# A change to a kernel

A Trainium2 kernel in Tile for eight cores. Each change is traced through the code before it is run; then its result is given, and at the end why.

## The inputs

From the reference program:

~~~python
kernel_name = 'mk_pixart_seq_d1_seqx_r4_846424'
~~~

The reference program's inputs, by name, type and shape, before any split over the cores:

~~~text
x: bfloat16 [32, 256, 256]
cond_1024: bfloat16 [32, 256]
ctx_1024: bfloat16 [32, 256, 256]
L0_xcond_W_mod: bfloat16 [256, 1536]
L0_xcond_b_mod: bfloat16 [1536]
L0_xcond_W_qkv: bfloat16 [256, 768]
L0_xcond_b_qkv: bfloat16 [768]
L0_xcond_W_proj: bfloat16 [256, 256]
L0_xcond_b_proj: bfloat16 [256]
L0_xcond_W_qc: bfloat16 [256, 256]
L0_xcond_b_qc: bfloat16 [256]
L0_xcond_W_kvc: bfloat16 [256, 512]
L0_xcond_b_kvc: bfloat16 [512]
L0_xcond_W_cproj: bfloat16 [256, 256]
L0_xcond_b_cproj: bfloat16 [256]
L0_xcond_W_mlp1: bfloat16 [256, 1024]
L0_xcond_b_mlp1: bfloat16 [1024]
L0_xcond_W_mlp2: bfloat16 [1024, 256]
L0_xcond_b_mlp2: bfloat16 [256]
~~~

## The kernel

This version passes the check below. Lines that stand in the diff are not repeated here, as marked.

~~~python
import numpy as np
from concourse import bass, mybir
from concourse.kernels.custom_comms.mesh import tile_mesh_allgather_device
BF = mybir.dt.bfloat16
F32 = mybir.dt.float32
ACT = mybir.ActivationFunctionType
ALU = mybir.AluOpType
ET = mybir.EngineType
LN_EPS = 1e-6
NB = 4
EXP_SET = "natural_log_exp_and_others"
GELU_SET = "gelu_apprx_tanh_and_others"
P = "L0_xcond_"
def input_shard_spec():
    s = ("core_a", "core_b", "hbm")
    return {"x": (s, None, None), "ctx_1024": (s, None, None), "cond_1024": (s, None)}
class Kern:
    def __init__(self, tc, ins, outs):
        self.tc, self.nc, self.ins, self.out = tc, tc.nc, ins, outs[0]
    def w(self, name):
        return self.ins[P + name]
    def load_w(self, eng, name, cols=None):
        src = self.w(name)
        K, N = src.shape
        k = K // 128
        t = self.const.tile([128, k, N], BF, name="sb_" + name)
        eng.dma_start(out=t[:], in_=src.rearrange("(k p) n -> p k n", p=128))
        return t
    def setup(self):
# ... lines 30 to 114 stand in the diff
        ps = self.ps.tile([128, 512], F32, name="pmod", tag="ot")
# ... lines 116 to 126 stand in the diff
        nc = self.nc
# ... lines 128 to 161 stand in the diff
        st = wk.tile([128, 2, 6], F32, name="st", tag="st", bufs=6)
        mv = wk.tile([128, 2, 2], F32, name="mv", tag="mv", bufs=6)
        for t in range(2):
# ... lines 165 to 184 stand in the diff
        ps = self.ps.tile([128, 2, 256], BF, name="pT", tag="ot")
        for f in range(2):
            for t in range(2):
                nc.tensor.transpose(ps[:, f, t * 128:(t + 1) * 128], src[:, t, f * 128:(f + 1) * 128], self.ident[:])
        o = self.wk.tile([128, 2, 256], BF, name=name, tag=name, bufs=bufs)
        if mod is None:
            nc.vector.tensor_copy(out=o[:], in_=ps[:])
        else:
            m = self.mod[mod]
            for f in range(2):
# ... lines 195 to 213 stand in the diff
            for k in range(2):
                nc.tensor.matmul(ps[:, m * 256:(m + 1) * 256], lhsT=W[:, k, col0 + m * 128:col0 + (m + 1) * 128], rhs=src[:, k, :],
                                 start=k == 0, stop=k == 1)
        kz = self.wk.tile([128, 2, 512], BF, name="kz", tag="kz" + key[0], bufs=2 if key[0] == "s" else 4)
        for par in range(2):
            nc.vector.tensor_scalar(out=kz[:, par, :], in0=ps[:], scalar1=self.mask[:, par:par + 1], scalar2=None, op0=ALU.mult)
        self.kz[key] = kz
    def v_proj(self, key, src, W, col0):
        nc = self.nc
        ps = self.ps.tile([128, 2, 256], F32, name="pv", tag="ot")
        for t in range(2):
            for k in range(2):
                nc.tensor.matmul(ps[:, t, :], lhsT=src[:, k, t * 128:(t + 1) * 128], rhs=W[:, k, col0:col0 + 256],
                                 start=k == 0, stop=k == 1)
        nc.vector.tensor_copy(out=self.vx[key][:, :, :, 0:16], in_=ps[:].rearrange("p t (h d) -> p t h d", d=16))
    def head_id(self, i):
# ... lines 230 to 249 stand in the diff
        o = self.ps.tile([128, 2, 8, 17], F32, name="po", tag="ot")
        for i in range(8 * f, 8 * f + 8):
            _, par, j = self.head_id(i)
            hl = 2 * j + par
            pt = self.pt.pop((key, i))
            for t in range(2):
                for kb in range(2):
                    nc.tensor.matmul(o[:, t, hl, :], lhsT=pt[:, kb * 256 + t * 128:kb * 256 + t * 128 + 128],
                                     rhs=self.vx[key][:, kb, f * 8 + hl, :], start=kb == 0, stop=kb == 1)
        r = self.R[:, (0 if a == "s" else NB) + b, f]
# ... lines 260 to 268 stand in the diff
        W = self.Wpg[b] if a == "s" else self.Wcproj
        src = self.T["at" + a, b]
# ... lines 271 to 468 stand in the diff
    with tc.sbuf_pool(name="const", bufs=1) as const, tc.sbuf_pool(name="wk", bufs=2) as wk:
        K.const, K.wk = const, wk
        with tc.psum_pool(name="psc", bufs=5) as psc, tc.psum_pool(name="ps", bufs=3) as ps:
            K.psc, K.ps = psc, ps
            K.run()
        every = const.tile([128, 8, NB * 512], BF, name="every")
        tile_mesh_allgather_device(tc, every[:], K.y[:].rearrange("p b t h -> p (b t h)"), "R p f -> S p R f",
                                   replica_groups=[list(range(8))])
        ov = outs[0].rearrange("(r b) (t p) h -> p r b t h", r=8, p=128)
        for r in range(8):
            nc.sync.dma_start(out=ov[:, r], in_=every[:, r, :].rearrange("p (b t h) -> p b t h", b=NB, t=2))
~~~

## The check

Each version is built for the chip and then run in the instruction-level simulator with its race detector on. The run must end, and the outputs must be finite and agree with the reference within bounds. A version can fail by a data race, a semaphore race, a deadlock, NaN or inf, wrong values, a read of memory that it has not written, or a refusal by the build. The simulator fills memory that was never written with NaN and refuses most reads of bytes that still belong to an earlier tile. Tile gives a tile its slot at its first write; tiles of one tag take their slots in the order in which the code first writes them, while other ready work may be reordered; a deadlock over slots is found when the kernel is built.

## Change 1, to the kernel above

~~~diff
--- before.py
+++ after.py
@@ -30,85 +30,106 @@
         nc, tc, ins = self.nc, self.tc, self.ins
         c = self.const
         nc.scalar.preload_act_table_set(EXP_SET)
-        self.x = [c.tile([128, 2, 256], BF, name=f"x{b}") for b in range(NB)]
-        self.ctx = [c.tile([128, 2, 256], BF, name=f"c{b}") for b in range(NB)]
-        def ldx(eng, t, src, b):
-            eng.dma_start(out=t[b][:], in_=src[b].rearrange("(t p) h -> p t h", p=128))
-        ldx(nc.sync, self.x, ins["x"], 0)
-        cT = c.tile([128, 2, NB], BF, name="cT")
-        for k in range(2):
-            nc.scalar.dma_start(out=cT[:, k, :], in_=ins["cond_1024"][:, k * 128:(k + 1) * 128].rearrange("b p -> p b"))
-        wmod = self.w("W_mod")
-        self.Wmod = c.tile([128, 2, 1536], BF, name="Wmod")
-        nc.sync.dma_start(out=self.Wmod[:, :, 0:512], in_=wmod[:, 0:512].rearrange("(k p) n -> p k n", p=128))
-        rows = c.tile([128, 128], BF, name="brows")
-        nc.gpsimd.memset(rows[:], 0.0)
-        off = 0
-        self.bcol = {}
-        for n, lo, hi in (("b_mod", 0, 1536), ("b_qkv", 0, 256), ("b_qkv", 512, 768), ("b_qc", 0, 256),
-                          ("b_kvc", 256, 512), ("b_mlp1", 0, 1024)):
-            nb = (hi - lo) // 128
-            nc.scalar.dma_start(out=rows[off:off + nb, :], in_=self.w(n)[lo:hi].rearrange("(r c) -> r c", c=128))
-            self.bcol[(n, lo)] = off
-            off += nb
-        nc.sync.dma_start(out=(t := c.tile([128, 2, 768], BF, name="Wqkv"))[:],
-                          in_=self.w("W_qkv").rearrange("(k p) n -> p k n", p=128))
-        self.Wqkv = t
-        ldx(nc.sync, self.ctx, ins["ctx_1024"], 0)
-        for b in range(1, NB):
-            ldx(nc.sync, self.x, ins["x"], b)
-        nc.sync.dma_start(out=self.Wmod[:, :, 512:1536], in_=wmod[:, 512:1536].rearrange("(k p) n -> p k n", p=128))
-        self.Wproj = self.load_w(nc.sync, "W_proj")
-        self.Wkvc = self.load_w(nc.sync, "W_kvc")
-        self.Wqc = self.load_w(nc.sync, "W_qc")
-        for b in range(1, NB):
-            ldx(nc.sync, self.ctx, ins["ctx_1024"], b)
-        bc = {}
-        for n, lo in (("b_proj", 0), ("b_cproj", 0), ("b_mlp2", 0), ("b_mod", 512), ("b_mod", 1280)):
-            t = c.tile([128, 256], BF, name=f"bc_{n}{lo}")
-            nc.gpsimd.dma_start(out=t[:], in_=self.w(n)[lo:lo + 256].partition_broadcast(128))
-            bc[(n, lo)] = t
-        self.bc = bc
-        self.Wcproj = self.load_w(nc.sync, "W_cproj")
-        self.W1 = self.load_w(nc.sync, "W_mlp1")
-        self.W2 = self.load_w(nc.sync, "W_mlp2")
-        idf = c.tile([128, 128], BF, name="ident")
-        nc.vector.memset(idf[:], 1.0)
-        nc.gpsimd.affine_select(out=idf[:], in_=idf[:], pattern=[[-1, 128]], compare_op=ALU.is_equal, fill=0.0, base=0,
-                                channel_multiplier=1)
-        self.ident = idf
+        self.ident = c.tile([128, 128], BF, name="ident")
+        nc.gpsimd.memset(self.ident[:], 1.0)
+        nc.gpsimd.affine_select(out=self.ident[:], in_=self.ident[:], pattern=[[-1, 128]], compare_op=ALU.is_equal, fill=0.0,
+                                base=0, channel_multiplier=1)
+        self.warm = c.tile([128, 512], BF, name="warm")
+        nc.vector.memset(self.warm[:], 0.0)
+        self.mhalf = c.tile([128, 2], F32, name="mhalf")
+        nc.vector.memset(self.mhalf[:], -0.5)
+        self.ones = c.tile([1, 256], BF, name="ones")
+        nc.vector.memset(self.ones[:], 1.0)
         mk = c.tile([128, 4, 2, 16], BF, name="mk_src")
         nc.vector.memset(mk[:], 0.0)
         nc.vector.memset(mk[:, :, 0, :], 1.0)
-        prod = c.tile([128, 128], F32, name="mk_prod")
-        nc.vector.tensor_tensor(out=prod[:], in0=idf[:], in1=mk[:].rearrange("p a b c -> p (a b c)"), op=ALU.mult)
-        self.mask = c.tile([128, 2], F32, name="mask")
-        nc.vector.reduce_sum(out=self.mask[:, 0:1], in_=prod[:], axis=mybir.AxisListType.X)
-        nc.vector.tensor_scalar(out=self.mask[:, 1:2], in0=self.mask[:, 0:1], scalar1=-1.0, scalar2=1.0, op0=ALU.mult, op1=ALU.add)
-        self.epsc = c.tile([128, 1], F32, name="epsc")
-        nc.vector.memset(self.epsc[:], LN_EPS)
-        e = c.tile([128, 2, NB], F32, name="sl_e")
-        nc.scalar.activation(out=e[:], in_=cT[:], func=ACT.Exp, scale=-1.0)
-        nc.vector.tensor_scalar(out=e[:], in0=e[:], scalar1=1.0, scalar2=None, op0=ALU.add)
-        nc.vector.reciprocal(out=e[:], in_=e[:])
-        self.scT = c.tile([128, 2, NB], BF, name="scT")
-        nc.vector.tensor_tensor(out=self.scT[:], in0=cT[:], in1=e[:], op=ALU.mult)
+        self.mk = mk
+        x, ctx, wmod = ins["x"], ins["ctx_1024"], self.w("W_mod")
+        x0 = c.tile([128, 1, 2, 256], BF, name="x0")
+        xr = c.tile([128, NB - 1, 2, 256], BF, name="xr")
+        c0 = c.tile([128, 1, 2, 256], BF, name="c0")
+        cr = c.tile([128, NB - 1, 2, 256], BF, name="cr")
+        self.x = [x0[:, 0]] + [xr[:, b] for b in range(NB - 1)]
+        self.ctx = [c0[:, 0]] + [cr[:, b] for b in range(NB - 1)]
+        def tok(src, lo, hi):
+            return src[lo:hi].rearrange("b (t p) h -> p b t h", p=128)
+        nc.sync.dma_start(out=x0[:], in_=tok(x, 0, 1))
+        self.cond = c.tile([2 * NB, 128], BF, name="cond")
+        nc.scalar.dma_start(out=self.cond[:], in_=ins["cond_1024"].rearrange("b (k c) -> (b k) c", c=128))
+        self.Wmod = c.tile([128, 2, 1536], BF, name="Wmod")
+        nc.sync.dma_start(out=self.Wmod[:, :, 0:512], in_=wmod[:, 0:512].rearrange("(k p) n -> p k n", p=128))
+        self.rowsA = c.tile([12, 128], BF, name="rowsA")
+        nc.scalar.dma_start(out=self.rowsA[:], in_=self.w("b_mod").rearrange("(r c) -> r c", c=128))
+        self.Wqkv = self.load_w(nc.sync, "W_qkv")
+        self.brow = {}
+        def row(eng, n, lo, hi):
+            t = c.tile([1, hi - lo], BF, name=f"row_{n}{lo}")
+            eng.dma_start(out=t[:], in_=self.w(n)[lo:hi].unsqueeze(0))
+            self.brow[n, lo] = t
+        row(nc.scalar, "b_qkv", 0, 256)
+        nc.sync.dma_start(out=xr[:], in_=tok(x, 1, NB))
+        nc.sync.dma_start(out=self.Wmod[:, :, 512:1536], in_=wmod[:, 512:1536].rearrange("(k p) n -> p k n", p=128))
+        self.rowsB = c.tile([12, 128], BF, name="rowsB")
+        row(nc.sync, "b_mod", 512, 768)
+        row(nc.sync, "b_proj", 0, 256)
+        nc.sync.dma_start(out=self.rowsB[0:2, :], in_=self.w("b_qkv")[512:768].rearrange("(r c) -> r c", c=128))
+        nc.sync.dma_start(out=self.rowsB[2:4, :], in_=self.w("b_kvc")[256:512].rearrange("(r c) -> r c", c=128))
+        nc.sync.dma_start(out=self.rowsB[4:12, :], in_=self.w("b_mlp1").rearrange("(r c) -> r c", c=128))
+        self.Wproj = self.load_w(nc.sync, "W_proj")
+        row(nc.sync, "b_qc", 0, 256)
+        self.Wqc = self.load_w(nc.sync, "W_qc")
+        nc.sync.dma_start(out=c0[:], in_=tok(ctx, 0, 1))
+        self.Wkvc = self.load_w(nc.sync, "W_kvc")
+        self.Wcproj = self.load_w(nc.sync, "W_cproj")
+        row(nc.sync, "b_cproj", 0, 256)
+        nc.sync.dma_start(out=cr[:], in_=tok(ctx, 1, NB))
+        row(nc.sync, "b_mod", 1280, 1536)
+        row(nc.sync, "b_mlp2", 0, 256)
+        self.W1 = self.load_w(nc.sync, "W_mlp1")
+        self.W2 = self.load_w(nc.sync, "W_mlp2")
         self.vx = {}
-        for a in ("s", "c"):
-            for b in range(NB):
+        for b in range(NB):
+            for a in ("s", "c"):
                 t = c.tile([128, 2, 16, 17], BF, name=f"vx{a}{b}")
                 nc.gpsimd.memset(t[:, :, :, 16:17], 1.0)
                 self.vx[a, b] = t
         self.R = c.tile([128, 2 * NB, 2, 2, 8], F32, name="Rall")
-        self.bT = c.tile([128, 40], F32, name="bT")
-        self.bTb = c.tile([128, 40], BF, name="bTb")
-        self.rows, self.nrows = rows, off
+    def masks(self):
+        nc, c = self.nc, self.const
+        prod = c.tile([128, 128], F32, name="mk_prod")
+        nc.vector.tensor_tensor(out=prod[:], in0=self.ident[:], in1=self.mk[:].rearrange("p a b c -> p (a b c)"), op=ALU.mult)
+        self.mask = c.tile([128, 2], F32, name="mask")
+        nc.vector.reduce_sum(out=self.mask[:, 0:1], in_=prod[:], axis=mybir.AxisListType.X)
+        nc.vector.tensor_scalar(out=self.mask[:, 1:2], in0=self.mask[:, 0:1], scalar1=-1.0, scalar2=1.0, op0=ALU.mult, op1=ALU.add)
+        self.sel = c.tile([NB, NB, 128], BF, name="sel")
+        nc.vector.tensor_copy(out=self.sel[:], in_=self.ident[0:NB, 0:NB].unsqueeze(2).to_broadcast([NB, NB, 128]))
+    def warm_up(self, n):
+        ps = self.ps.tile([128, 512], F32, name="pw", tag="ot")
+        for _ in range(n):
+            self.nc.tensor.matmul(ps[:], lhsT=self.warm[:, 0:128], rhs=self.warm[:], start=True, stop=True)
+    def silu(self):
+        nc, c = self.nc, self.const
+        e = c.tile([2 * NB, 128], F32, name="sl_e")
+        nc.scalar.activation(out=e[:], in_=self.cond[:], func=ACT.Exp, scale=-1.0)
+        nc.vector.tensor_scalar(out=e[:], in0=e[:], scalar1=1.0, scalar2=None, op0=ALU.add)
+        nc.vector.reciprocal(out=e[:], in_=e[:])
+        s = c.tile([2 * NB, 128], BF, name="sl_s")
+        nc.vector.tensor_tensor(out=s[:], in0=self.cond[:], in1=e[:], op=ALU.mult)
+        ps = self.ps.tile([128, 2, 256], BF, name="psl", tag="ot")
+        nc.tensor.transpose(ps[:, 0, 0:2 * NB], s[:], self.ident[0:2 * NB, 0:2 * NB])
+        nc.tensor.transpose(ps[:, 0, 16:28], self.rowsA[:], self.ident[0:12, 0:12])
+        self.scT = c.tile([128, NB, 2], BF, name="scT")
+        nc.vector.tensor_copy(out=self.scT[:], in_=ps[:, 0, 0:2 * NB].rearrange("p (b k) -> p b k", k=2))
+        self.bA = c.tile([128, 12], F32, name="bA")
+        nc.vector.tensor_copy(out=self.bA[:], in_=ps[:, 0, 16:28])
     def bias_T(self):
-        nc = self.nc
+        nc, c = self.nc, self.const
         ps = self.ps.tile([128, 2, 256], BF, name="pbT", tag="ot")
-        nc.tensor.transpose(ps[:, 0, 0:128], self.rows[:], self.ident[:])
-        nc.vector.tensor_copy(out=self.bT[:, 0:self.nrows], in_=ps[:, 0, 0:self.nrows])
-        nc.vector.tensor_copy(out=self.bTb[:, 0:self.nrows], in_=ps[:, 0, 0:self.nrows])
+        nc.tensor.transpose(ps[:, 0, 0:12], self.rowsB[:], self.ident[0:12, 0:12])
+        self.b1 = c.tile([128, 8], F32, name="b1")
+        self.bv = c.tile([128, 4], BF, name="bv")
+        nc.vector.tensor_copy(out=self.bv[:], in_=ps[:, 0, 0:4])
+        nc.vector.tensor_copy(out=self.b1[:], in_=ps[:, 0, 4:12])
     def mod_cols(self, which):
         nc, c = self.nc, self.const
         base = 0 if which == 0 else 768
@@ -116,11 +137,11 @@
         for i in range(4):
             for k in range(2):
                 nc.tensor.matmul(ps[:, i * NB:(i + 1) * NB], lhsT=self.Wmod[:, k, base + i * 128: base + (i + 1) * 128],
-                                 rhs=self.scT[:, k, :], start=k == 0, stop=k == 1)
+                                 rhs=self.scT[:, :, k], start=k == 0, stop=k == 1)
         t = c.tile([128, 4, NB], F32, name=f"mod{which}")
-        o = self.bcol["b_mod", 0] + base // 128
+        o = base // 128
         nc.vector.tensor_tensor(out=t[:], in0=ps[:, 0:4 * NB].rearrange("p (i b) -> p i b", b=NB),
-                                in1=self.bT[:, o:o + 4].unsqueeze(2).to_broadcast([128, 4, NB]), op=ALU.add)
+                                in1=self.bA[:, o:o + 4].unsqueeze(2).to_broadcast([128, 4, NB]), op=ALU.add)
         nc.vector.tensor_scalar(out=t[:, 2:4, :], in0=t[:, 2:4, :], scalar1=1.0, scalar2=None, op0=ALU.add)
         self.mod[which] = t
     def gate_bc(self, which, b):
@@ -128,34 +149,36 @@
         lo = 512 if which == 0 else 1280
         ps = self.ps.tile([128, 512], F32, name="pg", tag="ot")
         for k in range(2):
-            nc.tensor.matmul(ps[:, 0:256], lhsT=self.scT[:, k, b:b + 1].to_broadcast([128, 128]), rhs=self.Wmod[:, k, lo:lo + 256],
-                             start=k == 0, stop=k == 1)
-        t = self.const.tile([128, 256], BF if which == 0 else F32, name=f"gate{which}_{b}")
-        nc.vector.tensor_tensor(out=t[:], in0=ps[:, 0:256], in1=self.bc["b_mod", lo][:], op=ALU.add)
-        self.gate[which, b] = t
+            nc.tensor.matmul(ps[:, 0:256], lhsT=self.scT[:, b, k:k + 1].to_broadcast([128, 128]), rhs=self.Wmod[:, k, lo:lo + 256],
+                             start=k == 0, stop=False)
+        nc.tensor.matmul(ps[:, 0:256], lhsT=self.ones[:, 0:128], rhs=self.brow["b_mod", lo][:], start=False, stop=True)
         if which == 0:
             wg = self.const.tile([128, 2, 256], BF, name=f"Wpg{b}")
-            nc.vector.tensor_tensor(out=wg[:], in0=self.Wproj[:], in1=t[:].unsqueeze(1).to_broadcast([128, 2, 256]), op=ALU.mult)
+            nc.vector.tensor_tensor(out=wg[:], in0=self.Wproj[:], in1=ps[:, 0:256].unsqueeze(1).to_broadcast([128, 2, 256]), op=ALU.mult)
             self.Wpg[b] = wg
-            ba = self.const.tile([128, 256], F32, name=f"ba{b}")
-            nc.gpsimd.tensor_tensor(out=ba[:], in0=self.beff["s"][:], in1=t[:], op=ALU.mult)
-            xb = self.const.tile([128, 2, 256], F32, name=f"xb{b}")
-            nc.gpsimd.tensor_tensor(out=xb[:], in0=self.x[b][:], in1=ba[:].unsqueeze(1).to_broadcast([128, 2, 256]), op=ALU.add)
-            self.xb[b] = xb
         else:
-            bm = self.const.tile([128, 256], F32, name=f"bm{b}")
-            nc.gpsimd.tensor_tensor(out=bm[:], in0=self.bc["b_mlp2", 0][:], in1=t[:], op=ALU.mult)
-            self.bm[b] = bm
+            t = self.const.tile([128, 256], F32, name=f"gate{b}")
+            nc.vector.tensor_copy(out=t[:], in_=ps[:, 0:256])
+            self.gate[b] = t
     def beff_row(self, a):
-        nc = self.nc
-        col = self.bcol[("b_qkv", 512) if a == "s" else ("b_kvc", 256)]
-        W = self.Wproj if a == "s" else self.Wcproj
+        nc, c = self.nc, self.const
+        W, n, col = (self.Wproj, NB, 0) if a == "s" else (self.Wcproj, 1, 2)
         ps = self.ps.tile([128, 512], F32, name="pbe", tag="ot")
         for k in range(2):
-            nc.tensor.matmul(ps[:, 0:256], lhsT=self.bTb[:, col + k:col + k + 1].to_broadcast([128, 128]), rhs=W[:, k, :],
-                             start=k == 0, stop=k == 1)
-        t = self.const.tile([128, 256], F32, name=f"beff{a}")
-        nc.vector.tensor_tensor(out=t[:], in0=ps[:, 0:256], in1=self.bc["b_proj" if a == "s" else "b_cproj", 0][:], op=ALU.add)
+            nc.tensor.matmul(ps[0:n, 0:256], lhsT=self.bv[:, col + k:col + k + 1].to_broadcast([128, n]), rhs=W[:, k, :],
+                             start=k == 0, stop=False)
+        nc.tensor.matmul(ps[0:n, 0:256], lhsT=self.ones[:, 0:n], rhs=self.brow["b_proj" if a == "s" else "b_cproj", 0][:],
+                         start=False, stop=True)
+        t = c.tile([n, 256], BF, name=f"beff{a}")
+        if a == "s":
+            for k in range(2):
+                nc.tensor.matmul(ps[0:n, 256:512], lhsT=self.scT[:, :, k], rhs=self.Wmod[:, k, 512:768], start=k == 0, stop=False)
+            nc.tensor.matmul(ps[0:n, 256:512], lhsT=self.ones[:, 0:n], rhs=self.brow["b_mod", 512][:], start=False, stop=True)
+            g = c.tile([n, 256], F32, name="gateS")
+            nc.vector.tensor_copy(out=g[:], in_=ps[0:n, 256:512])
+            nc.vector.tensor_tensor(out=t[:], in0=ps[0:n, 0:256], in1=g[:], op=ALU.mult)
+        else:
+            nc.vector.tensor_copy(out=t[:], in_=ps[0:n, 0:256])
         self.beff[a] = t
     def ln_stats(self, src, key):
         nc, wk = self.nc, self.wk
@@ -165,20 +188,18 @@
             nc.vector.bn_stats(out=st[:, t, :], in_=src[:, t, :])
         for t in range(2):
             nc.vector.bn_aggr(out=mv[:, t, :], in_=st[:, t, :])
-        nm = wk.tile([128, 2], F32, name="nm", tag="nm", bufs=6)
-        nc.vector.tensor_scalar(out=nm[:], in0=mv[:, :, 0], scalar1=-1.0, scalar2=None, op0=ALU.mult)
-        self.lnst[key] = (mv, nm)
+        self.lnst[key] = mv
     def ln_apply(self, src, key, eng=None):
         nc, wk = self.nc, self.wk
-        mv, nm = self.lnst[key]
+        mv = self.lnst[key]
         rs = wk.tile([128, 2], F32, name="rs", tag="rs", bufs=6)
-        nc.scalar.activation(out=rs[:], in_=mv[:, :, 1], func=ACT.Ln, bias=self.epsc[:])
-        nc.scalar.activation(out=rs[:], in_=rs[:], func=ACT.Exp, scale=-0.5)
-        xn = wk.tile([128, 2, 256], BF, name="xn", tag="xn", bufs=4)
+        nc.gpsimd.tensor_scalar(out=rs[:], in0=mv[:, :, 1], scalar1=LN_EPS, scalar2=None, op0=ALU.add)
+        nc.gpsimd.tensor_tensor(out=rs[:], in0=rs[:], in1=self.mhalf[:], op=ALU.pow)
+        xn = wk.tile([128, 2, 256], BF, name="xn", tag="xn", bufs=6)
         eng = eng or nc.gpsimd
         for t in range(2):
-            eng.tensor_scalar(out=xn[:, t, :], in0=src[:, t, :], scalar1=nm[:, t:t + 1], scalar2=rs[:, t:t + 1],
-                              op0=ALU.add, op1=ALU.mult)
+            eng.tensor_scalar(out=xn[:, t, :], in0=src[:, t, :], scalar1=mv[:, t, 0:1], scalar2=rs[:, t:t + 1],
+                              op0=ALU.subtract, op1=ALU.mult)
         self.xn[key] = xn
     def transpose_to(self, key, src, name, mod=None, b=None, bufs=3):
         nc = self.nc
@@ -195,19 +216,18 @@
                 nc.vector.tensor_scalar(out=o[:, f, :], in0=ps[:, f, :], scalar1=m[:, 2 + f, b:b + 1], scalar2=m[:, f, b:b + 1],
                                         op0=ALU.mult, op1=ALU.add)
         self.T[key] = o
-    def q_proj(self, key, src, W, col0, bcol):
+    def q_proj(self, key, src, W, col0, brow):
         nc = self.nc
         ps = self.ps.tile([128, 512], F32, name="pq", tag="ot")
         for m in range(2):
             for k in range(2):
                 nc.tensor.matmul(ps[:, m * 256:(m + 1) * 256], lhsT=W[:, k, col0 + m * 128:col0 + (m + 1) * 128], rhs=src[:, k, :],
-                                 start=k == 0, stop=k == 1)
+                                 start=k == 0, stop=False)
+            nc.tensor.matmul(ps[:, m * 256:(m + 1) * 256], lhsT=brow[:, m * 128:(m + 1) * 128], rhs=self.ones[:], start=False, stop=True)
         q = self.wk.tile([128, 2, 256], BF, name="qT", tag="qT", bufs=3)
-        for m in range(2):
-            nc.vector.tensor_scalar(out=q[:, m, :], in0=ps[:, m * 256:(m + 1) * 256], scalar1=self.bT[:, bcol + m:bcol + m + 1],
-                                    scalar2=None, op0=ALU.add)
+        nc.vector.tensor_copy(out=q[:], in_=ps[:].rearrange("p (f n) -> p f n", f=2))
         self.q[key] = q
-    def k_proj(self, key, src, W, col0, fast=False):
+    def k_proj(self, key, src, W, col0):
         nc = self.nc
         ps = self.ps.tile([128, 512], F32, name="pk", tag="ot")
         for m in range(2):
@@ -230,20 +250,27 @@
         f, r = divmod(i, 8)
         par, j = divmod(r, 4)
         return f, par, j
-    def scores(self, key, heads):
+    def scores(self, key, i0, widths):
         nc = self.nc
         q, kz = self.q[key], self.kz[key]
-        pss = {i: self.psc.tile([128, 512], F32, name="sc", tag="sc") for i in heads}
+        tiles, where, i = [], {}, i0
+        for w in widths:
+            ps = self.psc.tile([128, w, 512], F32, name="sc", tag=f"sc{w}", bufs=2 if w == 2 else 1)
+            tiles.append((ps, i, w))
+            for n in range(w):
+                where[i] = ps[:, n]
+                i += 1
         for kb in range(2):
-            for i in heads:
+            for i in where:
                 f, par, j = self.head_id(i)
-                nc.tensor.matmul(pss[i][:, kb * 256:(kb + 1) * 256],
+                nc.tensor.matmul(where[i][:, kb * 256:(kb + 1) * 256],
                                  lhsT=kz[32 * j:32 * j + 32, par, f * 256 + kb * 128:f * 256 + kb * 128 + 128],
                                  rhs=q[32 * j:32 * j + 32, f, :], start=True, stop=True)
-        for i in heads:
-            pt = self.wk.tile([128, 512], BF, name="pt", tag="pt", bufs=20)
-            nc.scalar.activation(out=pt[:], in_=pss[i][:], func=ACT.Exp, scale=0.25)
-            self.pt[key, i] = pt
+        for ps, i, w in tiles:
+            pt = self.wk.tile([128, w, 512], BF, name="pt", tag=f"pt{w}", bufs=10 if w == 2 else 8)
+            nc.scalar.activation(out=pt[:], in_=ps[:], func=ACT.Exp, scale=0.25)
+            for n in range(w):
+                self.pt[key, i + n] = pt[:, n]
     def av(self, key, f):
         nc = self.nc
         a, b = key
@@ -260,9 +287,8 @@
         nc.vector.reciprocal(out=r, in_=o[:, :, :, 16])
         if f == 0:
             self.at[key] = self.wk.tile([128, 2, 256], BF, name="at", tag="at", bufs=3)
-        for t in range(2):
-            nc.vector.tensor_tensor(out=self.at[key][:, t, f * 128:(f + 1) * 128].rearrange("p (h d) -> p h d", d=16),
-                                    in0=o[:, t, :, 0:16], in1=r[:, t, :].unsqueeze(2).to_broadcast([128, 8, 16]), op=ALU.mult)
+        nc.vector.tensor_tensor(out=self.at[key][:, :, f * 128:(f + 1) * 128].rearrange("p t (h d) -> p t h d", d=16),
+                                in0=o[:, :, :, 0:16], in1=r.unsqueeze(3).to_broadcast([128, 2, 8, 16]), op=ALU.mult)
     def proj(self, key, nm):
         nc = self.nc
         a, b = key
@@ -271,198 +297,208 @@
         ps = self.ps.tile([128, 2, 256], F32, name="pp", tag="ot")
         for t in range(2):
             for k in range(2):
-                nc.tensor.matmul(ps[:, t, :], lhsT=src[:, k, t * 128:(t + 1) * 128], rhs=W[:, k, :], start=k == 0, stop=k == 1)
-        res = self.xb[b] if a == "s" else self.x1p[b]
-        o = self.wk.tile([128, 2, 256], F32, name=nm, tag=nm, bufs=2)
-        nc.vector.tensor_tensor(out=o[:], in0=ps[:], in1=res[:], op=ALU.add)
+                nc.tensor.matmul(ps[:, t, :], lhsT=src[:, k, t * 128:(t + 1) * 128], rhs=W[:, k, :], start=k == 0, stop=False)
+            bl = self.sel[:, b, :] if a == "s" else self.ones[:, 0:128]
+            nc.tensor.matmul(ps[:, t, :], lhsT=bl, rhs=self.beff[a][:], start=False, stop=True)
+        res = self.x[b] if a == "s" else self.x1[b][:]
+        o = self.wk.tile([128, 2, 256], F32, name=nm, tag=nm, bufs=4)
+        nc.vector.tensor_tensor(out=o[:], in0=ps[:], in1=res, op=ALU.add)
+        (self.x1 if a == "s" else self.x2)[b] = o
         self.ln_stats(o, (nm, b))
-        o2 = self.wk.tile([128, 2, 256], F32, name=nm + "p", tag=nm + "p", bufs=4)
-        add = self.beff["c"] if a == "s" else self.bm[b]
-        if a == "s":
-            self.x1[b], self.x1p[b] = o, o2
-        else:
-            self.x2[b], self.x2p[b] = o, o2
-        return lambda: nc.gpsimd.tensor_tensor(out=o2[:], in0=o[:], in1=add[:].unsqueeze(1).to_broadcast([128, 2, 256]), op=ALU.add)
-    def mlp1(self, bs, m):
+        self.ln_apply(o, (nm, b), nc.vector if key == ("c", NB - 1) else None)
+    def mlp1(self, bs, g):
         nc = self.nc
         n = len(bs)
-        ps = self.ps.tile([128, 512], F32, name="ph", tag="ot")
-        for k in range(2):
-            for i, b in enumerate(bs):
-                nc.tensor.matmul(ps[:, i * 256:(i + 1) * 256], lhsT=self.W1[:, k, m * 128:(m + 1) * 128], rhs=self.T["x2", b][:, k, :],
-                                 start=k == 0 and i == 0, stop=k == 1, skip_group_check=True)
-        if m == 0:
+        w = 4 // n
+        if g == 0:
             for b in bs:
                 self.h[b] = self.wk.tile([128, 8, 256], BF, name="hT", tag="hT", bufs=3)
-        c = self.bcol["b_mlp1", 0] + m
-        for i, b in enumerate(bs):
-            nc.scalar.activation(out=self.h[b][:, m, :], in_=ps[:, i * 256:(i + 1) * 256], func=ACT.Gelu_apprx_tanh, bias=self.bT[:, c:c + 1])
+        ps = self.psc.tile([128, 2, 512], F32, name="ph", tag="sc2", bufs=2)
+        pv = ps[:].rearrange("p a b -> p (a b)").rearrange("p (m i c) -> p m i c", m=w, i=n)
+        for mi in range(w):
+            m = g * w + mi
+            for i, b in enumerate(bs):
+                for k in range(2):
+                    nc.tensor.matmul(pv[:, mi, i, :], lhsT=self.W1[:, k, m * 128:(m + 1) * 128], rhs=self.T["x2", b][:, k, :],
+                                     start=k == 0, stop=k == 1)
+                nc.scalar.activation(out=self.h[b][:, m, :], in_=pv[:, mi, i, :], func=ACT.Gelu_apprx_tanh, bias=self.b1[:, m:m + 1])
     def mlp2(self, b):
         nc = self.nc
         ps = self.ps.tile([128, 2, 256], F32, name="py", tag="ot")
         for t in range(2):
             for k in range(8):
-                nc.tensor.matmul(ps[:, t, :], lhsT=self.h[b][:, k, t * 128:(t + 1) * 128], rhs=self.W2[:, k, :], start=k == 0, stop=k == 7)
+                nc.tensor.matmul(ps[:, t, :], lhsT=self.h[b][:, k, t * 128:(t + 1) * 128], rhs=self.W2[:, k, :], start=k == 0, stop=False)
+            nc.tensor.matmul(ps[:, t, :], lhsT=self.ones[:, 0:128], rhs=self.brow["b_mlp2", 0][:], start=False, stop=True)
         y = self.wk.tile([128, 2, 256], F32, name="y0", tag="y0", bufs=2)
-        nc.vector.tensor_tensor(out=y[:], in0=ps[:], in1=self.gate[1, b][:].unsqueeze(1).to_broadcast([128, 2, 256]), op=ALU.mult)
-        nc.vector.tensor_tensor(out=self.y[:, b, :, :], in0=y[:], in1=self.x2p[b][:], op=ALU.add)
+        nc.vector.tensor_tensor(out=y[:], in0=ps[:], in1=self.gate[b][:].unsqueeze(1).to_broadcast([128, 2, 256]), op=ALU.mult)
+        nc.vector.tensor_tensor(out=self.y[:, b, :, :], in0=y[:], in1=self.x2[b][:], op=ALU.add)
     def run(self):
         tc, nc = self.tc, self.nc
-        for n in "mod gate Wpg xb bm beff lnst xn T q kz pt at x1 x1p x2 x2p h".split():
+        for n in "mod gate Wpg beff lnst xn T q kz pt at x1 x2 h".split():
             setattr(self, n, {})
         self.y = self.const.tile([128, NB, 2, 256], BF, name="yout")
-        self.setup()
-        PEC = 0.513
         tasks = []
-        def T(name, cost, deps, emit, prio, bank=0.9):
-            tasks.append(dict(name=name, cost=cost, deps=deps, emit=emit, prio=prio, bank=bank))
-        LNL, TL = 2300, 1500
-        T("bT", 200, [], self.bias_T, -20)
-        T("mod0", 600, [("bT", 400)], lambda: self.mod_cols(0), -19)
+        def T(name, stages, deps, emit, prio, bank=True):
+            tasks.append(dict(name=name, stages=stages, deps=deps, emit=emit, prio=prio, bank=bank))
+        C = 0.47
         order = [("s", 0), ("s", 1), ("s", 2), ("c", 0), ("s", 3), ("c", 1), ("c", 2), ("c", 3)]
         start = {k: i * 16 for i, k in enumerate(order)}
+        load = dict(cond=2400, x0=2400, xr=5500, wmod=3700, wqkv=5000, wmodr=7000, rowsB=8000, wproj=8500, wqc=9000, c0=9500,
+                    wkvc=10000, wcproj=10500, cr=11000, w1=12500, w2=13500)
+        T("mask", [("DVE", 600)], [], self.masks, -40, False)
+        T("warm", [("PE", 3500)], [], lambda: self.warm_up(8), -39)
+        T("silu", [("ACT", 100), ("DVE", 600), ("PE", 100), ("DVE", 200)], ["cond"], self.silu, -30)
+        T("bT", [("PE", 100), ("DVE", 200)], ["rowsB"], self.bias_T, 0)
+        T("mod0", [("PE", 600), ("DVE", 250)], ["silu", "wmod"], lambda: self.mod_cols(0), -28)
+        LN, AP = 820, 1250
         for b in range(NB):
             pr = start["s", b] - 20
             def lnx(b=b):
                 self.ln_stats(self.x[b], ("x", b))
                 self.ln_apply(self.x[b], ("x", b), nc.vector if b == 0 else None)
-            T(f"lnx{b}", 0, [], lnx, pr, None)
-            T(f"xT{b}", 270, [(f"lnx{b}", LNL), ("mod0", 500)], lambda b=b: self.transpose_to(("x", b), self.xn["x", b], "xT", 0, b), pr)
-            T(f"qs{b}", 525, [(f"xT{b}", 1200)], lambda b=b: self.q_proj(("s", b), self.T["x", b], self.Wqkv, 0, self.bcol["b_qkv", 0]), pr)
-            T(f"ks{b}", 525, [(f"xT{b}", 1200)], lambda b=b: self.k_proj(("s", b), self.T["x", b], self.Wqkv, 256), pr)
-            T(f"vs{b}", 525, [(f"xT{b}", 1200)], lambda b=b: self.v_proj(("s", b), self.T["x", b], self.Wqkv, 512), pr + 10)
-        T("beffs", 270, [("bT", 400)], lambda: self.beff_row("s"), 2)
-        T("beffc", 270, [("bT", 400)], lambda: self.beff_row("c"), 6)
-        T("mod1", 600, [("bT", 400)], lambda: self.mod_cols(1), 30)
+            T(f"lnx{b}", [("DVE", LN), ("POOL", 150), ("DVE", 520)] if b == 0 else [("DVE", LN), ("POOL", AP)], ["x0" if b == 0 else "xr"], lnx,
+              pr - (12 if b == 0 else 6), False)
+            T(f"xT{b}", [("PE", 512 * C), ("DVE", 640)], [f"lnx{b}", "mod0"], lambda b=b: self.transpose_to(("x", b), self.xn["x", b], "xT", 0, b), pr)
+            T(f"qs{b}", [("PE", 1536 * C), ("DVE", 600)], [f"xT{b}", "wqkv"],
+              lambda b=b: self.q_proj(("s", b), self.T["x", b], self.Wqkv, 0, self.brow["b_qkv", 0]), pr)
+            T(f"ks{b}", [("PE", 1024 * C), ("DVE", 1316)], [f"xT{b}", "wqkv"], lambda b=b: self.k_proj(("s", b), self.T["x", b], self.Wqkv, 256), pr)
+            T(f"vs{b}", [("PE", 1024 * C), ("DVE", 600)], [f"xT{b}", "wqkv"], lambda b=b: self.v_proj(("s", b), self.T["x", b], self.Wqkv, 512), pr + 8)
+        T("beffs", [("PE", 1500 * C), ("DVE", 700)], ["bT", "wproj", "wmodr", "silu"], lambda: self.beff_row("s"), 2)
+        T("beffc", [("PE", 768 * C), ("DVE", 340)], ["bT", "wcproj"], lambda: self.beff_row("c"), 30)
+        T("mod1", [("PE", 600), ("DVE", 250)], ["silu", "wmodr"], lambda: self.mod_cols(1), 50)
         for b in range(NB):
-            T(f"g0{b}", 270, [("beffs", 700)], lambda b=b: self.gate_bc(0, b), start["s", b] + 4)
-            T(f"g1{b}", 270, [], lambda b=b: self.gate_bc(1, b), start["c", b] - 2)
-            pr = start["c", b] - 18
+            T(f"g0{b}", [("PE", 768 * C), ("DVE", 610)], ["silu", "wmodr", "wproj"], lambda b=b: self.gate_bc(0, b), start["s", b] + 6)
+            T(f"g1{b}", [("PE", 768 * C), ("DVE", 340)], ["silu", "wmodr"], lambda b=b: self.gate_bc(1, b), start["c", b] + 8)
+            pr = start["c", b] - 14
             def lnc(b=b):
                 self.ln_stats(self.ctx[b], ("k", b))
                 self.ln_apply(self.ctx[b], ("k", b))
-            T(f"lnc{b}", 0, [], lnc, pr, None)
-            T(f"cT{b}", 270, [(f"lnc{b}", LNL)], lambda b=b: self.transpose_to(("k", b), self.xn["k", b], "cT"), pr)
-            T(f"kc{b}", 525, [(f"cT{b}", 1100)], lambda b=b: self.k_proj(("c", b), self.T["k", b], self.Wkvc, 0), pr)
-            T(f"vc{b}", 525, [(f"cT{b}", 1100)], lambda b=b: self.v_proj(("c", b), self.T["k", b], self.Wkvc, 256), pr + 4)
-        later = {}
+            T(f"lnc{b}", [("DVE", LN), ("POOL", AP)], ["c0" if b == 0 else "cr", f"HEAD{max(start['c', b] - 30, 0)}"], lnc, pr - 6, False)
+            T(f"cT{b}", [("PE", 512 * C), ("DVE", 600)], [f"lnc{b}"], lambda b=b: self.transpose_to(("k", b), self.xn["k", b], "cT"), pr)
+            T(f"kc{b}", [("PE", 1024 * C), ("DVE", 1316)], [f"cT{b}", "wkvc"], lambda b=b: self.k_proj(("c", b), self.T["k", b], self.Wkvc, 0), pr)
+            T(f"vc{b}", [("PE", 1024 * C), ("DVE", 600)], [f"cT{b}", "wkvc"], lambda b=b: self.v_proj(("c", b), self.T["k", b], self.Wkvc, 256), pr + 4)
         for a in "sc":
             for b in range(NB):
+                last = (a, b) == ("c", NB - 1)
                 pr = start[a, b] + (6 if a == "s" else 10)
+                if last:
+                    pr = 60
                 for f in range(2):
-                    T(f"av{a}{b}{f}", 850, [(f"E{a}{b}{f * 8 + 7}", 250)] + ([(f"v{a}{b}", 900)]),
-                      lambda a=a, b=b, f=f: self.av((a, b), f), pr)
-                T(f"aT{a}{b}", 270, [(f"av{a}{b}1", 1700)], lambda a=a, b=b: self.transpose_to(("at" + a, b), self.at[a, b], "aT"), pr)
+                    T(f"av{a}{b}{f}", [("PE", 700), ("DVE", 450)], [f"E{a}{b}{f * 8 + 7}", f"v{a}{b}"], lambda a=a, b=b, f=f: self.av((a, b), f), pr)
+                T(f"aT{a}{b}", [("PE", 512 * C), ("DVE", 600)], [f"av{a}{b}1"], lambda a=a, b=b: self.transpose_to(("at" + a, b), self.at[a, b], "aT"), pr)
                 nm = "x1" if a == "s" else "x2"
-                def pj(a=a, b=b, nm=nm):
-                    later[a, b] = self.proj((a, b), nm)
-                T(f"pj{a}{b}", 525, [(f"aT{a}{b}", 1100), (f"g0{b}" if a == "s" else f"g1{b}", 1500)] + ([("beffc", 500)] if a == "s" else []), pj, pr)
-                def lnp(a=a, b=b, nm=nm):
-                    self.ln_apply((self.x1 if a == "s" else self.x2)[b], (nm, b), nc.vector if (a, b) == ("c", 3) else None)
-                    later[a, b]()
-                T(f"ln{nm}{b}", 0, [(f"pj{a}{b}", 1900)], lnp, pr, None)
+                T(f"pj{a}{b}", [("PE", 1536 * C), ("DVE", 610 + LN)] + ([("POOL", 150), ("DVE", 640)] if last else [("POOL", AP)]),
+                  [f"aT{a}{b}"] + ([f"g0{b}", "beffs"] if a == "s" else ["beffc", "wcproj"]), lambda a=a, b=b, nm=nm: self.proj((a, b), nm), pr)
                 md = None if a == "s" else 1
-                T(f"{nm}T{b}", 270, [(f"ln{nm}{b}", 1800)] + ([] if a == "s" else [("mod1", 500)]),
+                T(f"{nm}T{b}", [("PE", 512 * C), ("DVE", 620)], [f"pj{a}{b}"] + ([] if a == "s" else ["mod1"]),
                   lambda b=b, nm=nm, md=md: self.transpose_to((nm, b), self.xn[nm, b], nm + "T", md, b), pr)
                 if a == "s":
-                    T(f"qc{b}", 525, [(f"x1T{b}", 1100)], lambda b=b: self.q_proj(("c", b), self.T["x1", b], self.Wqc, 0, self.bcol["b_qc", 0]), pr)
+                    T(f"qc{b}", [("PE", 1536 * C), ("DVE", 600)], [f"x1T{b}", "wqc"],
+                      lambda b=b: self.q_proj(("c", b), self.T["x1", b], self.Wqc, 0, self.brow["b_qc", 0]), pr)
         groups = [((0, 1), 112), ((2,), 128), ((3,), 128)]
         gate_at = {}
         for bs, at in groups:
-            for m in range(8):
-                T(f"m1{bs[0]}_{m}", 270 * len(bs), [(f"x2T{b}", 1200) for b in bs] + [(f"HEAD{at}", 0)], lambda bs=bs, m=m: self.mlp1(bs, m), 105 + bs[0], 1.2)
+            ng = 4 if len(bs) == 2 else 2
+            for g in range(ng):
+                T(f"m1{bs[0]}_{g}", [("PE", 2048 * C), ("ACT", 4 * 295)], [f"x2T{b}" for b in bs] + [f"HEAD{at}", "w1", "bT"],
+                  lambda bs=bs, g=g: self.mlp1(bs, g), 105 + bs[0], "sc2")
             for b in bs:
-                T(f"m2{b}", 2150, [(f"m1{bs[0]}_7", 1200)], lambda b=b: self.mlp2(b), 108 + b, 1.5)
-            gate_at.setdefault(at, []).append([f"m1{bs[0]}_{m}" for m in range(8)])
-        with tc.manual_schedule(engines={ET.PE, ET.Activation}):
-            self.simulate(tasks, order, start, gate_at)
-    def simulate(self, tasks, order, start, gate_at):
+                T(f"m2{b}", [("PE", 4608 * C), ("DVE", 1210)], [f"m1{bs[0]}_{ng - 1}", f"g1{b}", "w2"], lambda b=b: self.mlp2(b), 108 + b)
+            gate_at.setdefault(at, []).append([f"m1{bs[0]}_{g}" for g in range(ng)])
+        with tc.manual_schedule(engines={ET.PE, ET.Activation, ET.DVE, ET.Pool}):
+            self.setup()
+            self.simulate(tasks, order, gate_at, load)
+    def simulate(self, tasks, order, gate_at, load):
         nc = self.nc
         heads = [(k, i) for k in order for i in range(16)]
-        NH, RING, G = len(heads), 5, 3
-        fin, E = {}, [None] * NH
-        t, act, n = 0.0, 0.0, 0
-        banks = [0.0, 0.0, 0.0]
+        NH, LAT = len(heads), 130
+        fin = dict(load)
+        fin["HEAD0"] = 0
+        eng = dict(PE=0.0, DVE=700.0, POOL=1800.0, ACT=1400.0)
+        n = 0
+        ring = {"ot": [0.0] * 3, "sc2": [0.0] * 2, "sc1": [0.0]}
+        burst = {0: (2, 1), 3: (2,), 5: (2, 1)}
         pend = sorted(tasks, key=lambda d: d["prio"])
         gelu_mode = False
-        fin["HEAD128"] = fin["HEAD112"] = None
-        log = []
+        self.log = log = []
         def ready(d):
             r = 0.0
-            for nm, lag in d["deps"]:
-                if fin.get(nm) is None:
+            for nm in d["deps"]:
+                if nm not in fin:
                     return None
-                r = max(r, fin[nm] + lag)
+                r = max(r, fin[nm] + LAT)
+            if d["bank"]:
+                r = max(r, min(ring["sc2" if d["bank"] == "sc2" else "ot"]) + LAT)
             return r
         while n < NH or pend:
-            if n in gate_at and fin.get(f"HEAD{n}") is None:
-                fin[f"HEAD{n}"] = t
-            blocked = n in gate_at and any(nm not in fin for g in gate_at[n] for nm in g)
-            g = 0
-            if n < NH and not blocked:
+            t = eng["PE"]
+            fin.setdefault(f"HEAD{n}", t)
+            for m in range(n):
+                fin.setdefault(f"HEAD{m}", t)
+            tr = None
+            if n < NH and not (n in gate_at and any(nm not in fin for g in gate_at[n] for nm in g)):
                 (a, b), i = heads[n]
-                g = min(G, 8 - i % 8, NH - n)
-                g = min(g, 4)
-                ok = [fin.get(f"q{a}{b}"), fin.get(f"k{a}{b}")]
-                if None in ok:
-                    tr = None
-                else:
-                    last = n + g - 1 - RING
-                    tr = max(ok[0] + 900, ok[1] + 1400, E[last] + 150 if last >= 0 else 0)
-            else:
-                tr = None
+                if f"q{a}{b}" in fin and f"k{a}{b}" in fin:
+                    tr = max(fin[f"q{a}{b}"], fin[f"k{a}{b}"]) + LAT
+                    for w in burst[i % 8]:
+                        tr = max(tr, min(ring[f"sc{w}"]) + LAT)
             if tr is not None and tr <= t + 50:
                 if gelu_mode:
                     nc.scalar.preload_act_table_set(EXP_SET)
                     gelu_mode = False
-                    act += 1300
-                self.scores((a, b), list(range(i, i + g)))
-                t = max(t, tr) + 110 + 270 + 110
-                for k in range(g):
-                    act = max(act, t + 200) + 480
-                    E[n + k] = act
-                    fin[f"E{a}{b}{i + k}"] = act
+                    eng["ACT"] += 1300
+                ws = burst[i % 8]
+                self.scores((a, b), i, ws)
+                t = eng["PE"] = max(t, tr) + 108 + 4 * 64 + 108
                 log.append((round(t), f"S{a}{b}:{i}"))
-                n += g
+                for w in ws:
+                    eng["ACT"] = max(eng["ACT"], t + LAT) + 112 + 366 * w
+                    r = ring[f"sc{w}"]
+                    r[r.index(min(r))] = eng["ACT"]
+                    for _ in range(w):
+                        fin[f"E{a}{b}{i}"] = eng["ACT"]
+                        i += 1
+                        n += 1
                 continue
             best, cand = None, []
             for d in pend:
                 r = ready(d)
                 if r is None:
                     continue
-                if d["bank"] is not None:
-                    r = max(r, min(banks))
-                cand.append(r)
+                e0 = d["stages"][0][0]
+                if e0 != "PE":
+                    r = max(r, eng[e0])
                 if r <= t + 30:
                     best = d
                     break
+                cand.append(r)
             if best is None:
                 nxt = [r for r in cand if r > t] + ([tr] if tr is not None else [])
                 assert nxt, ("stuck", t, n, [d["name"] for d in pend])
-                t = min(nxt)
+                eng["PE"] = min(nxt)
                 continue
             d = best
             pend.remove(d)
-            if d["name"].startswith("m1"):
-                if not gelu_mode:
-                    nc.scalar.preload_act_table_set(GELU_SET)
-                    gelu_mode = True
-                    act = max(act, t) + 1300
+            if d["name"].startswith("m1") and not gelu_mode:
+                nc.scalar.preload_act_table_set(GELU_SET)
+                gelu_mode = True
+                eng["ACT"] = max(eng["ACT"], t) + 1300
             d["emit"]()
-            t += d["cost"]
-            if d["name"].startswith("m1"):
-                act = max(act, t + 200) + 360 * (d["cost"] // 270)
-                end = act
-            else:
-                end = t
-            if d["bank"] is not None:
-                banks[banks.index(min(banks))] = end + d["bank"] * 1000
-            if d["name"].startswith("ln"):
-                act += 200
-            fin[d["name"]] = end
+            e = max(t, ready(d)) - LAT
+            for g, c in d["stages"]:
+                if not (g == "ACT" and d["name"].startswith("m1")):
+                    e += LAT
+                    e = eng[g] = max(e, eng[g]) + c
+                else:
+                    e = eng[g] = max(e + LAT, eng[g] + c)
+                if g == "PE" and d["name"] == "warm":
+                    pass
+            if d["bank"]:
+                r = ring["sc2" if d["bank"] == "sc2" else "ot"]
+                r[r.index(min(r))] = e if d["name"][:2] != "pj" else e - 1000
+            fin[d["name"]] = e
             log.append((round(t), d["name"]))
-        self.log = log
-        self.est = t
+        self.est = dict(eng)
 def kernel(tc, ins, outs):
     nc = tc.nc
     K = Kern(tc, ins, outs)
~~~

### Trace

1. Hunks in order.
 - Setup is rewritten: `x0/xr`, `c0/cr`, `cond [8,128]`, `rowsA/rowsB [12,128]`, one-row biases `brow`, `ones`, `warm`, `mhalf`. New `masks`, `warm_up`, `silu`; `bias_T` gives `b1` and `bv`.
 - `mod_cols`, `gate_bc` and `beff_row` use `scT [128,NB,2]` and bias matmuls.
 - `ln_apply` takes the inverse root on Pool; `xn` gets 6 slots.
 - `q_proj` adds its bias by matmul. `scores` uses tags `sc2`/`sc1` and `pt2`/`pt1`.
 - `av`, `proj`, `mlp1`, `mlp2` lose their separate bias adds.
 - `run` puts DVE and Pool into the manual schedule; `simulate` has a new time model.

2. PSUM space. `sc2` is [128,2,512] F32, 4 KiB or two banks, times 2 slots = 4 banks. `sc1` is one bank. `ot` has 3 slots of one bank. The total is 8, which is all of PSUM. `ph` shares `sc2` with the same shape. It fits.

3. SBUF. `pt` grows from 20 KiB to 10·2 + 8·1 = 28 KiB. `x1`, `x2` go from 2 slots each plus 4 each of the `p` copies (24 KiB) to 4 each (16 KiB). `xb`, `ba`, `bm` and the broadcast biases are gone. No growth remains.

4. Conditioning layout. `"b (k c) -> (b k) c"` makes row 2b+k, so the transposed column is 2b+k and `rearrange("p (b k) -> p b k", k=2)` gives `scT[:, b, k]`. Uses are `scT[:, :, k]` and `scT[:, b, k:k+1]`: consistent. The transposes write 8 and 12 bf16 columns from columns 0 and 16: even counts, word aligned, so the Trainium skill's pairing rule for 2-byte transposes is met. `bA` columns 0..3 and 6..9 match `base // 128`.

5. `rowsB`: rows 0–1 v bias, 2–3 kvc bias, 4–11 mlp1. `bv` takes 0:4 and `b1` takes 4:12; `col` is 0 or 2. All 12 rows are written before the transpose. No old `bcol`, `bT` or `nm` reference is left in the printed code.

6. Accumulation groups. In `q_proj` the m=0 group (k=0, k=1, bias) closes before m=1 starts. The next `start` clears bits in the bank but not data, and nothing later adds to the closed half. `beff_row`, `proj`, `mlp2` and `mlp1` also run groups one after another. The bias operands have K=1 on both sides (`ones`, `brow`), or K=4 (`sel`, `beff["s"]`). `sel[k,b,:]` is the identity column repeated, so the product selects row b. Values agree: x1 = x + gate·(proj + bias), y = gate·(mlp2 + bias) + x2.

7. One PSUM input per DVE instruction? `Wpg` has Wproj in SBUF and `ps`; `beff` copies the gate to `g` first; `av` reads `o` in PSUM and `r` in SBUF. All legal. Pool operands `rs`, `mv`, `mhalf`, `xn` and the sources are in SBUF. `pow` on Pool is not covered by the Trainium skill; nothing printed forbids it. The in-place `rs` stays in each core's own partitions. var+eps is positive, so there is no NaN.

8. Banks in `scores`: each head has its own bank and one row group 32j; both `kb` writes of a head share that row group. Different row groups therefore never share a bank within a burst. One activation reads two banks, which the skill allows on this chip. In `mlp1`, a gelu reads one half of a bank before the next matmul writes the other; Tile orders same-bank accesses of two engines.

9. Names and gating. Bursts go 0, 3, 5, 8, so n reaches 112 and 128 exactly; HEAD18, 50, 66, 82 are filled by `for m in range(n)`. Dependencies such as `vs0`, `vc0`, `E…7`, `g1b` all have producers. Lambdas read `brow` late, after `setup()`.

10. Do slots deadlock, as DVE is now in order? `kzs` has 2 slots and `qT` 3, neither in the model. The third `kzs` must not be emitted far ahead of s0's scores. Hand run: warm emitted at 130, PE 3630; mask, then silu (PE 5060), lnx0, mod0 6120, mod1 7130, xT0 ~7730, g10, bT, qs0 8880, ks0, vs0, beffs; first scores at 11778. DVE stays ahead of PE's clock, so `lnx1` must wait: g00, g01, beffc and others slip in, and lnx1 comes at about 16942 with n=13. The first 16 heads are emitted by about 18524.

11. Then lnx2 18562, xT1 19272, av s0 second half 20218, qs1, ks1 ~21640, xT2 ~22602. Scores of s1 begin at 23686; qs2 and ks2 come near 24926–25648 with n=21. So the third `kzs` follows all reads of s0's slot. `lnx3` still waits on DVE until after n=32 (about 30700), so ks3 and qs3 follow s1's scores.

12. The fifth `qT` (qc1) needs s1's last scores, near 30300; x1T1 follows av, transpose, projection and layer norm of s1, near 40000. The sixth (qs3) needs s2's last scores, near 38900, and follows qc1. Were qs3 emitted before those scores, DVE would wait only for scores, which need PE and ACT; a cycle would need PE to wait for DVE before those scores, for data or for an `ot` slot. This is not shown, and the margin was estimated only.

13. `pt`: a half takes 3 `pt2` and 2 `pt1`, so 10 and 8 slots cover over three halves. First av at n=13, second just after n=16, third at n=29: no overrun. `hT` has 3 slots; the fourth comes with `m13`, sorted behind `m20`, which frees the first. `x1`, `x2` have 4 slots for four tiles.

14. Weighing: values, operands, banks and writers close. The riskiest new access is DVE's in-order write to `qT`/`kz` slots; the run of step 11 closes the early trips by `lnx` waiting on `eng[e0]`. Later trips were estimated only. Deadlock is the remaining risk, a build refusal over `pow` a smaller one. The forecast is a pass.

Verdict before the run: it passes the check (chance of passing: 72 in 100).

### Result

The version passed the check.

## Why change 1 passed

A near version deadlocked:

~~~text
concourse.bass_interp.DeadlockException: Deadlock detected!
Tile gate0_302 (needed by I-303, InstTensorCopy from kernel.py::178) is waiting for a slot of tag 'gate0' (without tag= or offset=, a tile's tag is its name) of pool 'const' (bufs=1); all of that tag's slots are held by gate0_263.
Tile pbe_336 (needed by I-337, InstMatmult from kernel.py::168) is waiting for a slot of tag 'ot' of pool 'ps' (bufs=3); all of that tag's slots are held by pbe_294, pg_324, pg_330.
If the tiles on a line above must be live at the same time, raise bufs= for their tag or give some of them another tag.
[cut]
~~~

From that version to this one:

~~~diff
--- before.py
+++ after.py
@@ -175,5 +175,5 @@
                 nc.tensor.matmul(ps[0:n, 256:512], lhsT=self.scT[:, :, k], rhs=self.Wmod[:, k, 512:768], start=k == 0, stop=False)
             nc.tensor.matmul(ps[0:n, 256:512], lhsT=self.ones[:, 0:n], rhs=self.brow["b_mod", 512][:], start=False, stop=True)
-            g = c.tile([n, 256], F32, name="gate0")
+            g = c.tile([n, 256], F32, name="gateS")
             nc.vector.tensor_copy(out=g[:], in_=ps[0:n, 256:512])
             nc.vector.tensor_tensor(out=t[:], in0=ps[0:n, 0:256], in1=g[:], op=ALU.mult)
~~~

The easiest place to break is the pool `const`, opened with `bufs=1`, where a tile's tag is its name. `gate_bc(1, 0)` makes `name=f"gate{b}"`, that is `gate0`, and `mlp2(0)` reads it near the end. `beff_row("s")` makes `name="gateS"`, a tag of its own, so it waits for no gate.

The near version named that tile `gate0`. The model emits `g10` before `beffs`: g10 is chosen at about 7971, while `beffs` must first wait for the work on `bT` and then follow `qs0`, `ks0` and `vs0`. So `gate0_263` took the only slot. `gate0_302`, needed by the copy `nc.vector.tensor_copy(out=g[:], in_=ps[0:n, 256:512])`, waited for it.

Its release needs `mlp2(0)`, which needs the attention projections, and `pjs0` lists `beffs`. The copy would thus wait on its own descendant. DVE is also in the manual schedule, so that later read stands behind the copy.

The second message line follows: `pbe_294`, `pg_324` and `pg_330` hold all three `ot` slots, likely those of `beffs`, `g00` and `g01`, and the next `pbe` waits. The rule, one slot per name at `bufs=1`, comes from the code and the message.

On a chip. No chip run of this version is shown, and a pass in the simulator leaves that open.

The trace in hindsight. The forecast was right, but steps 1 and 11 are partly false. Step 1 says that `av` and `mlp1` lose a separate bias add: `av` had none, and `mlp1` takes its bias inside the gelu before and after the change. `mod_cols` uses no bias matmul either; it adds `bA` on DVE.

Step 11 puts `xT2` at about 22602, but `aTs0` is ready there and goes first, with priority 6 against 12. It also starts s1's scores at 23686, the end of `ks1`, without the `LAT` of 130; they begin at about 23816. A recount gives `xT2` at about 24760 with n=21, and `qs2` and `ks2` at about 26342 and 27064 with n=24. Its conclusion stands: the third `kzs` still follows all reads of s0's slot.

Step 10 came nearest: its order puts g10 ahead of beffs, exactly the order that makes a shared name fatal, and a recount gives the same 8880 for `qs0` and 11778 for the first scores. Its lnx1 at 16942 with n=13 also recounts. But no step compared the tile names of `const`; step 9 checked only task names, and step 14 put the risk in `qT`/`kz`.

The result settles, for this build and simulator, the `pow` doubt of step 7 and the margin of step 12, which rested on estimates. Steps 7 and 12 named no fault that the passing version shows.

To carry over. When a change adds tiles to a `bufs=1` pool, expand every formatted name and check that no two live tiles share one, above all when the earlier one's last reader depends on the later one.
